# A change to a kernel

A Trainium2 kernel in Tile. Each change is traced through the code before it is run; then its result is given, and at the end why.

## The inputs

From the reference program:

~~~python
kernel_name = 'mk_gnn_resnorm_d2_gnn_r16_d9120f'
def setup_inputs(seed: int=0):
    np.random.seed(seed)
    _w = jnp.asarray
    def _rec_inputs():
        import jax
        import jax.numpy as jnp
        _gk = jax.random.key(seed)
        x = -0.0003713 + 1 * jax.random.normal(jax.random.fold_in(_gk, 1), (6250, 256), jnp.float32)
        src = jax.random.randint(jax.random.fold_in(_gk, 2), (100000,), 0, 6250, jnp.int32)
        dst = jnp.minimum((6250 * jax.random.uniform(jax.random.fold_in(_gk, 3), (100000,)) ** 2.0).astype(jnp.int32), 99999)
        _o = jnp.argsort(dst, stable=True)
        src = src[_o]
        dst = dst[_o]
        edge_type_8 = jax.random.randint(jax.random.fold_in(_gk, 12), (100000,), 0, 8, jnp.int32)
        return (x, src, dst, edge_type_8)
    x, src, dst, edge_type_8 = _rec_inputs()
    def _L0_gnn_setup():
        import jax, jax.numpy as jnp
        import numpy as np
        N, E, D, R, L = (3125, 15625, 256, 8, 3)
        key = jax.random.key(seed)
        k = jax.random.split(key, 7)
        scale = 1.0 / np.sqrt(D)
        x = jax.random.normal(k[0], (N, D), dtype=jnp.float32)
        edge_index = jax.random.randint(k[1], (2, E), 0, N, dtype=jnp.int64)
        edge_type = jax.random.randint(k[2], (E,), 0, R, dtype=jnp.int64)
        W_rel = jax.random.normal(k[3], (L, R, D, D), dtype=jnp.float32) * scale
        W_root = jax.random.normal(k[4], (L, D, D), dtype=jnp.float32) * scale
        bias = jax.random.normal(k[5], (L, D), dtype=jnp.float32) * 0.02
        return {'x': x, 'edge_index': edge_index, 'edge_type': edge_type, 'W_rel': W_rel, 'W_root': W_root, 'bias': bias}
    _L0_gnn_all = _L0_gnn_setup()
    _L0_gnn_in = {k: v for k, v in _L0_gnn_all.items() if k in ('W_rel', 'W_root', 'bias')}
    del _L0_gnn_all
    def _L1_gnn_setup():
        import jax, jax.numpy as jnp
        import numpy as np
        N, IN_CH, HEADS, OUT_CH, E = (3125, 256, 4, 64, 50000)
        key = jax.random.key(seed)
        k1, k2, k3, k4, k5 = jax.random.split(key, 5)
        x = jax.random.normal(k1, (N, IN_CH), dtype=jnp.float32)
        edge_index = jax.random.randint(k2, (2, E), 0, N, dtype=jnp.int64)
        bw = float(np.sqrt(6.0 / (IN_CH + HEADS * OUT_CH)))
        ba = float(np.sqrt(6.0 / (HEADS + OUT_CH)))
        weight = jax.random.uniform(k3, (IN_CH, HEADS * OUT_CH), jnp.float32, -bw, bw)
        attn_l = jax.random.uniform(k4, (HEADS, OUT_CH), jnp.float32, -ba, ba)
        attn_r = jax.random.uniform(k5, (HEADS, OUT_CH), jnp.float32, -ba, ba)
        return {'x': x, 'edge_index': edge_index, 'weight': weight, 'attn_l': attn_l, 'attn_r': attn_r}
    _L1_gnn_all = _L1_gnn_setup()
    _L1_gnn_in = {k: v for k, v in _L1_gnn_all.items() if k in ('weight', 'attn_l', 'attn_r')}
    del _L1_gnn_all
    return {'x': x, 'src': src, 'dst': dst, 'edge_type_8': edge_type_8, 'L0_gnn_W_rel': _L0_gnn_in['W_rel'], 'L0_gnn_W_root': _L0_gnn_in['W_root'], 'L0_gnn_bias': _L0_gnn_in['bias'], 'L1_gnn_weight': _L1_gnn_in['weight'], 'L1_gnn_attn_l': _L1_gnn_in['attn_l'], 'L1_gnn_attn_r': _L1_gnn_in['attn_r']}
~~~

## The kernel

This version passes the check below. Parts that the changes do not touch are left out, as marked.

~~~python
import math
from contextlib import ExitStack
from itertools import chain
import concourse.bass as bass
import concourse.tile as tile
from concourse import bass_isa, mybir
from concourse.bass import ds
from concourse.masks import make_identity
from concourse._compat import with_exitstack
F32 = mybir.dt.float32
I32 = mybir.dt.int32
BF16 = mybir.dt.bfloat16
# ... lines 13 to 16 left out
ALU = mybir.AluOpType
AX = mybir.AxisListType
PSUM = bass.MemoryType.PSUM
SP = mybir.EngineType.SP
DRAM = bass.MemoryType.DRAM
DVE = mybir.EngineType.DVE
P = 128
EPS = 1e-5
GT = 4
NS = (4, 3)
PAD = 32
MARGIN = 800
CHUNK = 64
HOTS = (128, 192, 192)
FIRST = 32
SELS = 6
# ... lines 33 to 39 stand in the diff
AHEAD = 4
ALL, BOTH, HEAD, HEAVY, MID, END = (0, 1, 2), (1, 2), (0,), (0, 3), (1,), (2,)
LEAD = 10
FILL = 5
GWIN = 256
GK = 8
GCW = 512
class Plan:
    def __init__(self, N, E, R):
        self.N, self.E = N, E
        self.NT = (N + P - 1) // P
        self.T = (E + P - 1) // P
        self.CH = (self.T + P - 1) // P
        self.W = []
        for c in range(self.CH * P // WB):
            f = min(1.0, (c + 1) * WB * P / E)
            step = 2.0 * N * f / E
            self.W.append(min(PAD, math.ceil(P * step + 5 * math.sqrt(P) * step + 2)))
        self.WMAX = max(self.W)
# ... lines 59 to 62 left out
        for c in range(max(HOTS) // CHUNK):
            a, b = (E * math.sqrt(n * CHUNK / N) for n in (c, c + 1))
            self.bands.append((max(0, math.floor((a - NEAR - P) / P)),
# ... lines 66 to 75 left out
    def skipped(self, hot):
        t = 0
        while self.hot_high(t) < hot - 0.01:
            t += 1
        return t - t % GT
    def order(self, th):
# ... lines 82 to 86 left out
        for i, g in enumerate(b):
            while k < len(a) and k * n <= i * len(a):
                seq.append((0, a[k]))
                k += 1
            seq.append((1, g))
# ... lines 92 to 97 left out
    def high(self, t):
        return max(self.N * ((P * (t + 1) + MARGIN) / self.E) ** 2, 127.0)
    def low(self, t):
        low = self.N * (max(0.0, P * t - MARGIN) / self.E) ** 2 - 1.0
        return max(low, self.base + 1.0) if t >= self.TH else low
    def touched(self, t):
        hi = self.high(t)
        return (max(0, math.floor((self.low(t) - 1) / P)),
# ... lines 106 to 121 left out
):
    nc = tc.nc
    N, D = x.shape
    E = src.shape[0]
    L, R = w_rel.shape[0], w_rel.shape[1]
    H, DH = attn_l.shape
    KC = D // P
    pl = Plan(N, E, R)
    NT, T, CH, WMAX = pl.NT, pl.T, pl.CH, pl.WMAX
    LAST = N - (NT - 1) * P
    assert R * WMAX * KC <= 512 and E >= NT * P and NT <= P and NT % GT <= 1
# ... lines 133 to 142 left out
def fast(tc, const, pl, x, xs, xb, src, dst, edge_type, w_rel, w_root, bias, weight,
         attn_l, attn_r, out, flag):
    nc = tc.nc
    N, D = x.shape
    E = src.shape[0]
    L, R = w_rel.shape[0], w_rel.shape[1]
    H, DH = attn_l.shape
    KC = D // P
    NT, T, CH, WMAX = pl.NT, pl.T, pl.CH, pl.WMAX
    KR = KC * R
    with ExitStack() as top:
        tab = top.enter_context(tc.tile_pool(name="tab", bufs=1))
# ... lines 155 to 161 left out
        w1x = tab.tile([P, KC, D + 2 * H], F32, name="w1x")
        altab = tab.tile([P, NT, H], F32, name="altab")
        al3 = tab.tile([P, 3, NT, H], BF16, name="al3")
        ga = tab.tile([P, NT, H], F32, name="ga")
        hif = tab.tile([P, NT], F32, name="hif")
        yT0 = tab.tile([P, KC, P], F32, name="yT0")
        A = tab.tile([P, NT, CHUNK * R], U8, name="A")
# ... lines 169 to 179 left out
        with tc.tile_pool(name="ps_p", bufs=2, space=PSUM) as ps_p:
# ... lines 181 to 183 left out
        hp = top.enter_context(tc.tile_pool(name="hp", bufs=1))
        with ExitStack() as s:
            wp = s.enter_context(tc.tile_pool(name="wp", bufs=1))
            sp = s.enter_context(tc.tile_pool(name="sp", bufs=1))
            xp = s.enter_context(tc.tile_pool(name="xp", bufs=3))
            ps_w = s.enter_context(tc.tile_pool(name="ps_w", bufs=4, space=PSUM))
            ps_d = s.enter_context(tc.tile_pool(name="ps_d", bufs=1, space=PSUM))
            ps_h = s.enter_context(tc.tile_pool(name="ps_h", bufs=2, space=PSUM))
# ... lines 192 to 194 left out
            keep = {}
# ... lines 196 to 200 left out
            fold_weights(tc, mp, w1x, weight, attn_l, attn_r)
# ... lines 202 to 210 left out
            with tc.manual_schedule():
                keep.update(
                    tick=[0], want=[HEAD], job=[], stored=[set() for _ in range(L)],
                    left=[h // CHUNK * KC * ((NT + GT - 1) // GT) for h in HOTS],
                    cleared=[[] for _ in range(L)], summed=[[] for _ in range(L)])
                for l in range(L):
# ... lines 217 to 221 left out
                    assert (1, 0) not in ready
                    ready[1, 0] = max(ready[1, 3] + 6, ready[1, 1] - 12 + 6 * (l == 0))
                    opn = layer(
                        tc, pl, l, l == L - 1, groups, ready, S, hold, A, hd, key1, edges, cnts, flag,
                        idx, key, pos, iota, iota16, ident, load_w, bias_b, x, xs, xb, eps, w1x, altab, y,
                        (al3, ga, hif, yT0, lane, dst, iota_p, ones), keep,
                        mp, op, xp, hp, ps_w, ps_d, ps_h, H)
        with tc.manual_schedule():
            attention(tc, pl, opn, A, ga, keep["att"], ident, eps, y, out, H)
def tables(tc, pl, ps_t, src, dst, edge_type, ident, idx, key, pos, iota, iota_p, lane, edges, hd,
           key1, iota16, hif, flag, R, H):
    nc = tc.nc
    E, NT, T, CH, WMAX = pl.E, pl.NT, pl.T, pl.CH, pl.WMAX
    TF = E // P
    with tc.tile_pool(name="prep", bufs=1) as prep:
# ... lines 237 to 245 left out
        nc.scalar.copy(iota, row)
        nc.scalar.copy(iota16, row[:, :NT * R])
        raw, flt = [], []
        for i, (a, eng) in enumerate(((src, nc.sync), (dst, nc.scalar), (edge_type, nc.sync))):
# ... lines 250 to 255 left out
            if TF < T:
                eng.dma_start(r[n:n + 1, CH - 1], a[E - P:E].unsqueeze(0))
# ... lines 258 to 262 left out
            raw.append(r)
            flt.append(prep.tile([P, CH, P], F32, name=f"flt{i}"))
        sf, df, tf = flt
        parts = [(max(0, CH - 2), CH)]
        while parts[-1][0]:
            parts.append((max(0, parts[-1][0] - 4), parts[-1][0]))
# ... lines 269 to 277 left out
        for b, w in enumerate(pl.W):
# ... lines 279 to 301 left out
        at = prep.tile([P, CH], F32, name="at")
# ... lines 303 to 322 left out
        for c0, c1 in parts:
            nc.vector.tensor_copy(df[:, c0:c1], raw[1][:, c0:c1])
            nc.scalar.copy(tf[:, c0:c1], raw[2][:, c0:c1])
            nc.vector.tensor_reduce(lo[:, c0:c1], df[:, c0:c1], AX.X, ALU.min)
            nc.vector.tensor_tensor(lo2[:, c0:c1], lo[:, c0:c1], base[:, c0:c1], ALU.max)
            nc.vector.tensor_tensor(
                sf[:, c0:c1], df[:, c0:c1],
                lo2[:, c0:c1].unsqueeze(2).to_broadcast([P, c1 - c0, P]), ALU.subtract)
# ... lines 331 to 342 left out
        ph = ps_t.tile([P, 4 * P], F32, name="pt")
        for c in range(2):
            nc.tensor.transpose(ph[:, c * P:(c + 1) * P], df[:, c], ident)
        nc.vector.tensor_copy(hd, ph[:, :pl.TC])
        masked = prep.tile([P, 64], F32, name="masked")
        for h, k, t0, t1 in (
# ... lines 349 to 351 left out
            m = masked[:, :t1 - t0]
            nc.vector.tensor_scalar(m, ph[:, t0:t1], float(h) - 0.5, None, op0=ALU.is_gt)
            nc.vector.scalar_tensor_tensor(k, key[:, t0:t1], 1.0, m, op0=ALU.add, op1=ALU.mult)
# ... lines 355 to 363 left out
        s2 = raw[0][:, :2]
        nc.vector.tensor_scalar(tail, s2, float(NT // GT * GT * P) - 0.5, None, op0=ALU.is_gt)
        nc.vector.tensor_scalar(hi_i, s2, 2, P - 1, op0=ALU.arith_shift_right, op1=ALU.bitwise_and)
        nc.vector.tensor_copy(lane_f, hi_i)
        nc.vector.tensor_scalar(hi_i, s2, P - 1, None, op0=ALU.bitwise_and)
# ... lines 369 to 373 left out
        nc.vector.tensor_scalar(hi_i, s2, 9, None, op0=ALU.arith_shift_right)
        nc.vector.tensor_copy(pl_f, hi_i)
        nc.vector.scalar_tensor_tensor(pk, pl_f, float(R * GT), pk, op0=ALU.mult, op1=ALU.add)
        nc.vector.tensor_scalar(hi_i, s2, GT - 1, None, op0=ALU.bitwise_and)
# ... lines 378 to 382 left out
        nc.vector.scalar_tensor_tensor(pk, pk, float(P), lane_f, op0=ALU.mult, op1=ALU.add)
# ... lines 384 to 390 left out
        nc.vector.tensor_reduce(hi, df, AX.X, ALU.max)
# ... lines 392 to 400 left out
        nc.vector.tensor_scalar(a, hi, float(DB) - 0.5, None, op0=ALU.is_gt)
# ... lines 402 to 409 left out
        for c, (t0, t1) in enumerate(pl.bands):
            if t0:
                nc.vector.tensor_scalar(a, hi, float(c * CHUNK) - 0.5, None, op0=ALU.is_gt)
                nc.vector.tensor_scalar(b, tn, float(t0) - 0.5, None, op0=ALU.is_lt)
# ... lines 414 to 424 left out
        nc.vector.tensor_reduce(tot, bad, AX.X, ALU.add)
# ... lines 426 to 428 left out
def fold_weights(tc, mp, w1x, weight, attn_l, attn_r):
    nc = tc.nc
    D = weight.shape[0]
    H, DH = attn_l.shape
    KC = D // P
    nc.sync.dma_start(w1x[:, :, :D], weight.rearrange("(k p) e -> p k e", p=P))
    for i, a in enumerate((attn_r, attn_l)):
# ... lines 436 to 439 left out
        nc.vector.tensor_tensor(pr, w1x[:, :, :D], ab.unsqueeze(1).to_broadcast([P, KC, D]),
                                ALU.mult)
        for k in range(KC):
            nc.vector.tensor_reduce(w1x[:, k, D + i * H:D + (i + 1) * H],
                                    pr[:, k].rearrange("p (h d) -> p h d", h=H), AX.X, ALU.add)
def layer(tc, pl, l, final, groups, ready, S, hold, A, hd, key1, edges, cnts, flag, idx, key, pos, iota,
          iota16, ident, load_w, bias_b, x, xs, xb, eps, w1x, altab, y, att, keep, mp, op, xp, hp, ps_w, ps_d,
          ps_h, H):
    nc = tc.nc
    N, D = x.shape
    KC = D // P
    R = S[0].shape[1] // KC
    NT = pl.NT
# ... lines 453 to 456 left out
    early_ones = A.rearrange("p j s -> p (j s)").bitcast(F32)
# ... lines 458 to 480 left out
    def places(i):
        f, g = groups[i]
        _, v = nc.values_load_multi_w_load_instructions(
# ... lines 484 to 498 left out
    def windows(i, msg, oh):
# ... lines 500 to 504 left out
        for n, (q, t) in enumerate(reversed(list(enumerate(g)))):
            if n % nb == 0:
                pb = ps_w.tile([P, 512], F32, name="pw")
            pw = pb[:, (n % nb) * KC * w:(n % nb + 1) * KC * w]
# ... lines 509 to 516 left out
    def add(i, wins, vals):
        f, g = groups[i]
        n = NS[f]
        W = pl.W[g[0] // WB]
        for q, t, pw in wins:
# ... lines 522 to 547 left out
    def turn(t, xT=None):
        pt = ps_w.tile([P, 512], F32, name="pw")
# ... lines 550 to 553 left out
        nc.scalar.copy(xT.rearrange("p k n -> p (k n)"), pt[:, :D])
# ... lines 555 to 562 left out
        at = (j % NS[f]) * P
        return S[f][:, :, at:at + P]
    def dense(f, j, xT):
# ... lines 566 to 568 left out
        if final and xT is not None:
            load_residual(j)
        going[f].append(j)
# ... lines 572 to 574 left out
        for k in range(KC):
            for r in range(R):
                i = nc.tensor.matmul(pd[:, :D], s[:, k * R + r], wr[:, k, r],
                                     start=(xT is None and k == r == 0), stop=(k == KC - 1 and r == R - 1))
                tc.add_to_no_dep_group(f"used{l}_{f}_{j}", i.ins)
# ... lines 580 to 582 left out
        done[f].append(j)
        fin.append((f, j, pd))
    cleared, summed = keep["cleared"][l], keep["summed"][l]
    def clear(f, j):
        if f == 1:
            cleared.append(j)
        if final and j - NS[f] < (min(late) if f == 0 else 0):
            return
        i = nc.scalar.memzero(cols(f, j))
        tc.add_to_no_dep_group(f"used{l}_{f}_{j}", i.ins)
    def finish(f, j, pd):
# ... lines 594 to 599 left out
        if not final:
# ... lines 601 to 608 left out
            nc.scalar.copy(hb[:, 1], rest)
            nc.sync.dma_start(xs[l + 1][j * P:j * P + n, :], h[:n])
            keep["stored"][l].add(j)
# ... lines 612 to 629 left out
        log.append((step[0], (j, yt)))
    def logits(j, yt):
        yT = turn(yt, yT0 if j == 0 else None)
        if step[0] >= SEL_AT - 2:
            n = len(opn)
            opn.append(j)
        else:
            pending.append(j)
        if j in opn:
            nc.vector.tensor_scalar(keep["att"][0][:, :, n], hif, float(j), None, op0=ALU.is_equal)
        yield
        yield
        pt = ps_w.tile([P, 512], F32, name="pw")
        at = 0 if j == 0 else H
        for k in range(KC):
            nc.tensor.matmul(pt[:, at:2 * H], yT[:, k], w1x[:, k, D + at:D + 2 * H],
                             start=(k == 0), stop=(k == KC - 1))
        if j == 0:
            keep["vd"] = xp.tile([P, H], F32, name="vd", bufs=1)
            nc.vector.tensor_copy(keep["vd"], pt[:, :H])
        if j in opn:
            thirds(keep["att"][1][:, opn.index(j)], pt[:, H:2 * H])
# ... lines 652 to 655 left out
    def thirds(o, v):
        n = v.shape[0]
        r = xp.tile([P, H], F32, name="third", bufs=1)
        nc.vector.tensor_copy(o[:, 0], v)
        nc.vector.tensor_tensor(r[:n], v, o[:, 0], ALU.subtract)
        nc.vector.tensor_copy(o[:, 1], r[:n])
        nc.vector.tensor_tensor(o[:, 2], r[:n], o[:, 1], ALU.subtract)
    def buffer(k, dtype, cols):
        return hp.tile([P, cols], dtype, name=f"u{k}", tag=f"u{k}")
    def build():
# ... lines 666 to 670 left out
        assert LAST == P or NT % B == 1
# ... lines 672 to 678 left out
        def load(m):
            rs, n, g, v, _, _ = place(m)
# ... lines 681 to 684 left out
        for m in range(len(blocks)):
# ... lines 686 to 689 left out
            nc.scalar.copy(z[:, :, 0], v)
            yield MID
            nc.vector.tensor_tensor(w, v, z[:, :, 0], ALU.subtract)
            nc.scalar.copy(z[:, :, 1], w)
# ... lines 694 to 698 left out
    def lists():
# ... lines 700 to 703 left out
        at = 2 * CUT * M + 4 * P
# ... lines 705 to 710 left out
        more = hp.tile([P, P], I32, name="more")
        nc.vector.memset(one, 1.0)
        nc.vector.memset(ints, 0)
        nc.vector.memset(more, 0)
        keep["ints"] = [ints, more, more]
        chunks = range(max(HOTS) // CHUNK)
        for chunk in chunks:
            LO, HI = pl.bands[chunk]
            pc = ps_h.tile([P, 512], F32, name="ph")
            for t0 in range(LO, HI, CUT):
                t1 = min(HI, t0 + CUT)
                o = (t0 - LO) // CUT % 2 * CUT * M
                c = room[:, o:o + (t1 - t0) * M].rearrange("p (t n) -> p t n", n=M)
                nc.vector.tensor_tensor(
                    c, iota[:, chunk * CHUNK:chunk * CHUNK + M].unsqueeze(1).to_broadcast([P, t1 - t0, M]),
                    hd[:, t0:t1].unsqueeze(2).to_broadcast([P, t1 - t0, M]), ALU.is_gt)
                yield
                for t in range(t0, t1):
                    nc.tensor.matmul(pc[0:1, :M], one, c[:, t - t0],
# ... lines 730 to 741 left out
            nc.vector.tensor_reduce(wrong[:, 0:1], space, AX.X, ALU.add)
            nc.vector.tensor_tensor(flag, flag, wrong[:, 0:1], ALU.add)
            yield
        for chunk in chunks:
            rows_, place = placed(chunk)
            for a in range(chunk * CHUNK, (chunk + 1) * CHUNK, 4):
                b = a - chunk * CHUNK
                _, v = nc.values_load_multi_w_load_instructions(
                    hs[chunk][0:1, b:b + 4], engines=[SP], min_val=0, max_val=pl.bands[chunk][1] * P,
                    skip_runtime_bounds_check_because="a number of edges of the first edge tiles")
                for n in range(a, a + 4):
                    g, p = divmod(place[n, 0], P)
                    nc.sync.dma_start(
                        keep["ints"][chunk][p:p + rows_[n], g * P:(g + 1) * P],
                        edges[ds(v[n - a], rows_[n] * P)].rearrange("(m k) -> m k", k=P))
                yield
            keep["listed"] = chunk
    def placed(chunk):
        nodes = range(chunk * CHUNK, (chunk + 1) * CHUNK)
        rows_ = {n: pl.rows_of(n) for n in nodes}
        place, at = {}, CHUNK if chunk == 2 else 0
# ... lines 763 to 768 left out
        assert at <= (2 * P if chunk == 0 else chunk * CHUNK)
        return rows_, place
    def pause(k):
        until = tick[0] + k
        while tick[0] < until:
            yield HEAD
    def count(chunk, pace=BOTH):
# ... lines 776 to 779 left out
        while keep.get("listed", -1) < chunk:
# ... lines 781 to 783 left out
        nc.vector.tensor_copy(ef, keep["ints"][chunk])
        yield from pause(1)
        pt = ps_w.tile([P, 512], F32, name="pw")
# ... lines 787 to 801 left out
        work = hp.tile([P, 4096], BF16, name="u2", tag="u2")
        most = hp.tile([P, max(1, len(many))], F32, name="most")
        def low_of(k):
            return work[:, (k % LOWS) * LOW * P:(k % LOWS + 1) * LOW * P].rearrange(
                "p (a b) -> p a b", b=P)
        def sel_of(m):
            o = LOWS * LOW * P + (m % SELS) * NT * R
            return work[:, o:o + NT * R]
        for m in range(len(pairs) + SELS - 2):
            if m < len(pairs):
                n, i = pairs[m]
                q = place[n, i]
                if (q // LOW) not in lows:
                    lows[q // LOW] = low_of(len(lows))
                    b = q // LOW * LOW
                    nc.vector.tensor_tensor(
                        lows[q // LOW], iota[:, :P].unsqueeze(1).to_broadcast([P, LOW, P]),
                        lanes[:, b:b + LOW].unsqueeze(2).to_broadcast([P, LOW, P]), ALU.is_equal)
# ... lines 820 to 822 left out
                made.append((n, i, lows[q // LOW][:, q % LOW], oh))
            if m >= SELS - 2:
                n, i, low, oh = made.pop(0)
                if i == 0:
                    pc = ps_h.tile([P, 512], F32, name="ph")
                nc.tensor.matmul(pc[:, :NT * R], low, oh, start=(i == 0), stop=(i == rows_[n] - 1))
                if i == rows_[n] - 1:
                    c = n - nodes[0]
                    nc.scalar.copy(A[:, :, c * R:(c + 1) * R],
                                   pc[:, :NT * R].rearrange("p (j r) -> p j r", r=R))
                    if n in many:
                        nc.vector.tensor_reduce(most[:, many.index(n):many.index(n) + 1],
                                                pc[:, :NT * R], AX.X, ALU.max)
            if m % 2:
                yield pace
        nc.sync.dma_start(cnts[chunk], A.rearrange("p j s -> p (j s)"))
# ... lines 839 to 841 left out
        nc.vector.tensor_reduce(over[:, 0:1], most, AX.X, ALU.max)
# ... lines 843 to 845 left out
        pc = ps_h.tile([P, 512], F32, name="ph")
# ... lines 847 to 849 left out
    def products(l):
        B = GT
        C = CHUNK * R
        assert C == 512
# ... lines 854 to 857 left out
        room = A.rearrange("p j s -> p (j s)")
        sums = [room[:, c * 4 * KC * C:(c + 1) * 4 * KC * C].bitcast(F32).rearrange(
            "p (k c) -> p k c", k=KC) for c in cs]
        at = len(cs) * 4 * KC * C
# ... lines 862 to 868 left out
        def stored(m):
            return keep["layer"] == l or keep["stored"][l - 1].issuperset(loads[m])
        def load(m):
            js = loads[m]
            assert stored(m)
            keep["loaded"] = tick[0]
# ... lines 875 to 880 left out
            if full:
                assert full in (1, GT)
                nc.sync.dma_start(t[:, :full], table[js[0] * P:(js[0] + full) * P, :].rearrange(
                    "(p t) d -> p t d", p=P))
        def split_rows(m):
            g = len(loads[m])
            t = ts.pop(m)
            keep["loaded"] = None
            top, rest = tops[m] = buffer(0, F32R, B * D), buffer(1, F32R, B * D)
            nc.scalar.copy(top[:, :g * D], t[:, :g].rearrange("p t d -> p (t d)"))
            nc.vector.tensor_tensor(rest[:, :g * D], t[:, :g].rearrange("p t d -> p (t d)"),
                                    top[:, :g * D], ALU.subtract)
        def cast(n):
# ... lines 894 to 896 left out
            nc.scalar.copy(cn[:, :g * C], kept[m % 2][:, c * B * C:c * B * C + g * C])
        def multiply(n, k):
            m, c = units[n]
            ph = ps_h.tile([P, 512], F32, name="ph")
            g = len(loads[m])
            for i in range(g):
                for part in tops[m]:
                    nc.tensor.matmul(
                        ph[:, :C], part[:, i * D + k * P:i * D + (k + 1) * P],
# ... lines 906 to 908 left out
            return ph
        def add_up(n, k, ph):
            m, c = units[n]
            o = sums[c][:, k]
            if m == 0:
                nc.vector.tensor_copy(o, ph[:, :C])
            else:
                nc.vector.tensor_tensor(o, o, ph[:, :C], ALU.add)
        load_counts(0)
        while not stored(0):
# ... lines 919 to 924 left out
        for n, (m, c) in enumerate(units):
            more = m + 1 < len(loads)
            yield HEAVY
            ph = multiply(n, 0)
            yield MID
            if c == 0 and more:
# ... lines 931 to 934 left out
            add_up(n, 0, ph)
            yield HEAVY
            ph = multiply(n, 1)
            yield MID
            if c == len(cs) - 2 and more:
                while not stored(m + 1):
                    yield HEAD
                load(m + 1)
            if c == len(cs) - 1 and more:
                split_rows(m + 1)
            yield END
            add_up(n, 1, ph)
            if c == len(cs) - 1 and keep["layer"] == l and not keep["late"]():
                yield HEAD
        while not {3, 4} <= set(keep["cleared"][l]):
# ... lines 950 to 956 left out
        keep["summed"][l].append(True)
        yield HEAD
    al3, ga, hif, yT0, lane, dst, iota_p, ones = att
    pending, opn = [], []
    def marks():
        B = GT
        lane_i = xp.tile([P, 1], I32, name="lane_i", bufs=1)
        lane_f = xp.tile([P, 1], F32, name="lane_f", bufs=1)
        nc.vector.tensor_copy(lane_i, iota_p)
        nc.vector.tensor_scalar(lane_i, lane_i, DB - 1, None, op0=ALU.bitwise_and)
        nc.vector.tensor_copy(lane_f, lane_i)
        for j in range(0, NT, B):
            n = min(B, NT - j) * P
            t = mp.tile([P, GT, 3 * D], BF16, name="msg").rearrange("p q d -> p (q d)")
            ints = t[:, :4 * B * P].bitcast(I32)
# ... lines 972 to 989 stand in the diff
            v = room[:, at[0]:at[0] + n]
            at[0] += n
            return v if dtype is F32 else v.bitcast(dtype)
        mask = piece(NT * OPEN).rearrange("p (t n) -> p t n", n=OPEN)
        v3 = piece(OPEN * 3 * H // 2, BF16).rearrange("p (n c h) -> p n c h", n=OPEN, c=3)
        vd3 = piece(3 * H // 2, BF16).rearrange("p (c h) -> p c h", c=3)
# ... lines 996 to 1001 stand in the diff
        yield
        nc.vector.tensor_tensor(hot, iota[:, :NT].unsqueeze(1).to_broadcast([P, NT, NT]),
                                hif.unsqueeze(2).to_broadcast([P, NT, NT]), ALU.is_equal)
        while step[0] < SEL_AT:
            yield
        assert not pending
        split3(nc, xp, al3.rearrange("p c j h -> p c (j h)"), altab.rearrange("p j h -> p (j h)"))
        B, todo = 4, []
        parts = [range(a, min(a + B, NT)) for a in range(0, NT, B)]
        for m in range(len(parts) + 1):
            for j0, n, pb in todo:
                sel = buffer(1, F32, GT * D)[:, :n * NT * H].rearrange("p (a j h) -> p a j h", a=n, h=H)
                nc.vector.tensor_tensor(
                    sel, pb[:, :n * NT * H].rearrange("p (a j h) -> p a j h", a=n, h=H),
                    hot[:, j0:j0 + n].unsqueeze(3).to_broadcast([P, n, NT, H]),
                    ALU.mult)
                nc.vector.tensor_reduce(ga[:, j0:j0 + n], sel.rearrange("p a j h -> p a h j"),
                                        AX.X, ALU.add)
            todo = []
            if m < len(parts):
                js = parts[m]
                for j0 in range(js[0], js[-1] + 1, 2):
                    n = min(2, js[-1] + 1 - j0)
                    pb = ps_w.tile([P, 512], F32, name="pw")
                    for u in range(n):
                        for c in range(3):
                            nc.tensor.matmul(
                                pb[:, u * NT * H:(u + 1) * NT * H],
                                low[:, (j0 + u) * P:(j0 + u + 1) * P],
                                al3[:, c].rearrange("p j h -> p (j h)"),
# ... lines 1032 to 1069 stand in the diff
        if f == 0 or j not in late:
            last[j] = (i, f)
    fetch = {}
    for j, (i, f) in last.items():
        fetch.setdefault(max(0, i - 5), []).append(j)
    early = {}
    for j, (i, f) in last.items():
        early.setdefault(max(0, i - 2), []).append(j)
    held, turned, xTs = {}, [], {}
    ohs = [onehot(i) for i in range(min(AHEAD, NG))]
    fin, log = [], []
    def jobs():
        yield from build()
        built.append(True)
        while tick[0] < FIRST:
# ... lines 1085 to 1089 left out
        while True:
            yield ()
    def light():
        waits = keep.get("loaded")
# ... lines 1094 to 1097 left out
    def work(place, free=False):
        if place in want[0] and (want[0] != HEAVY or free or light()):
            n = sum(left)
            want[0] = next(job)
            if sum(left) < n:
                spent[0] += HOT_US
    def length(i):
        g = groups[i][1]
        w = R * pl.W[g[0] // WB] / 2400
        return len(g) * KC * (3 * max(0.026, w) if split(i) else 4 * w)
    want, step, spent = keep["want"], [0], [0.0]
    keep["layer"], keep["late"] = l, late_hot
    last_step = ready[1, 0] - 6 - 6 * (l == 0)
    built = []
    if l == 0:
# ... lines 1113 to 1119 stand in the diff
    def close():
        for c in closing[:]:
# ... lines 1122 to 1134 stand in the diff
        spent[0] = max(spent[0], STEP * i)
        work(0)
        for j in sorted(fetch.get(i, []), reverse=True):
            held[j] = load_rows(j)
        if i < NG:
            msg = gather(i)
            vals = places(i)
        if i + AHEAD < NG:
            ohs.append(onehot(i + AHEAD))
        for f, j, pd in fin:
            closing.append(finish(f, j, pd))
        for _ in range(1 if i < NG else 3):
            close()
        for j, yt in [t for k, t in log if k <= i - 2]:
            closing.append(logits(j, yt))
            next(closing[-1], None)
        log = [(k, t) for k, t in log if k > i - 2]
        for f, j, pd in fin:
            clear(f, j)
        fin.clear()
        if i == 1 and l:
            weights.append(load_w(l))
        if i < NG:
            if i == 0 and l:
                for p in FILL * (0, 1, 2):
                    work(p, True)
            wins = windows(i, msg, ohs.pop(0))
            spent[0] += length(i)
        work(1)
        n = PIECE * max(1, len(turned)) if i < NG else KC * (R + 1)
        while turned and n > 0:
            spent[0] += DENSE_US
            if next(turned[0], False) is False:
                turned.pop(0)
                break
            n -= 1
        close()
        if i < NG:
            add(i, wins, vals)
        close()
# ... lines 1175 to 1180 stand in the diff
        for f, j in sorted((k for k, r in ready.items() if r == i), key=lambda k: -k[1]):
            fold(f, j)
            kept = f == 1 and j in late
            assert summed or f == 0 or j > 1
            turned.append(dense(f, j, None if kept else xTs.pop(j)))
    assert not (turned or fin or log or held or xTs or closing)
    assert summed and (not final or next(job) == ()) and next(prep, 0) == 0
    return opn
def layernorm(nc, pool, o, z, n, eps, tag):
    st = pool.tile([P, n, 6], F32, name=f"st_{tag}")
    mv = pool.tile([P, n, 2], F32, name=f"mv_{tag}")
    rs = pool.tile([P, n], F32, name=f"rs_{tag}")
    for t in range(n):
        nc.vector.bn_stats(st[:, t], z[:, t])
        nc.vector.bn_aggr(mv[:, t], st[:, t])
# ... lines 1196 to 1200 left out
def store(nc, out, o, j0, g):
    N = out.shape[0]
    NT = (N + P - 1) // P
# ... lines 1204 to 1210 left out
def softmax(nc, a, s, m, g, H):
    nc.vector.scalar_tensor_tensor(a, s, 0.01, s, op0=ALU.mult, op1=ALU.max)
    nc.vector.tensor_reduce(m, a, AX.X, ALU.max)
    nc.vector.tensor_tensor(a, a, m.unsqueeze(2).to_broadcast([P, g, H]), ALU.subtract)
    nc.scalar.activation(a, a, AF.Exp)
    nc.vector.tensor_reduce(m, a, AX.X, ALU.add)
    nc.vector.reciprocal(m, m)
    nc.vector.tensor_tensor(a, a, m.unsqueeze(2).to_broadcast([P, g, H]), ALU.mult)
def halves(A):
    v = A.rearrange("p j s -> p (j s)").bitcast(BF16)
    n = v.shape[1] // 2
    return v[:, :n], v[:, n:]
# ... lines 1223 to 1229 left out
def attention(tc, pl, opn, A, ga, att, ident, eps, y, out, H):
    nc = tc.nc
    NT = pl.NT
    D = y.shape[1]
    DH = D // H
    NL = len(opn)
    assert H * DB == P and NL <= OPEN
    mask, v3, xt = att
    low, high = halves(A)
# ... lines 1239 to 1243 left out
    with ExitStack() as s:
        q1 = s.enter_context(tc.tile_pool(name="q1", bufs=1))
        q2 = s.enter_context(tc.tile_pool(name="q2", bufs=2))
        q3 = s.enter_context(tc.tile_pool(name="q3", bufs=len(parts)))
        ps_2 = s.enter_context(tc.tile_pool(name="ps_2", bufs=5, space=PSUM))
        ps_3 = s.enter_context(tc.tile_pool(name="ps_3", bufs=2, space=PSUM))
        ygs = []
        for js in parts:
# ... lines 1252 to 1254 left out
            ygs.append(t)
# ... lines 1256 to 1258 left out
        for t0 in range(0, NT, U):
            g = min(U, NT - t0)
            pg = ps_2.tile([P, 512], F32, name="p2")
            for u in range(g):
                nc.tensor.matmul(pg[:, u * C:(u + 1) * C], low[:, (t0 + u) * P:(t0 + u + 1) * P],
# ... lines 1264 to 1266 left out
            nc.vector.tensor_tensor(
                sel[:, :g], pg[:, :g * C].rearrange("p (t n q) -> p t n q", t=g, n=NL),
                mask[:, t0:t0 + g, :NL].unsqueeze(3).to_broadcast([P, g, NL, 3 * H]), ALU.mult)
            nc.vector.tensor_reduce(sc[:, t0:t0 + g],
                                    sel[:, :g].rearrange("p t n (c h) -> p t h (n c)", h=H),
                                    AX.X, ALU.add)
        nc.vector.tensor_tensor(sc, sc, ga, ALU.add)
# ... lines 1274 to 1276 left out
        def spread(c):
            js = parts[c]
            ab = abs_[c] = q2.tile([P, G, H, DB], F32, name="ab")
            nc.scalar.copy(ab[:, :len(js)],
                           a[:, js[0]:js[-1] + 1].unsqueeze(3).to_broadcast([P, len(js), H, DB]))
        def turned(c):
            js, ab = parts[c], abs_.pop(c)
            pbs[c] = []
            for u0 in range(0, len(js), 4):
                pb = ps_2.tile([P, 512], F32, name="p2")
                for u in range(u0, min(u0 + 4, len(js))):
                    nc.tensor.transpose(pb[:, (u - u0) * P:(u - u0 + 1) * P],
                                        ab[:, u].rearrange("p h d -> p (h d)"), ident)
                pbs[c].append((u0, pb))
        def weighted(c):
# ... lines 1292 to 1294 left out
            for u0, pb in pbs.pop(c):
                n = min(4, g - u0)
                e = (js[0] + u0) * P
                nc.vector.tensor_tensor(bt[:, u0:u0 + n].rearrange("p n q -> p (n q)"),
                                        pb[:, :n * P], high[:, e:e + n * P], ALU.mult)
            po = pos[c] = ps_3.tile([P, 512], F32, name="p3")
            for u in range(g):
                nc.tensor.matmul(po[:, u * DH:(u + 1) * DH], bt[:, u], xt, start=True, stop=True)
        def summed(js, po, yg):
            g = len(js)
            z = yg[:, :g].rearrange("p g (h d) -> p g h d", h=H)
            nc.vector.tensor_tensor(
                z, z, po[:, :g * DH].rearrange("p (g d) -> p g d", d=DH).unsqueeze(2)
                .to_broadcast([P, g, H, DH]), ALU.add)
# ... lines 1309 to 1337 left out
        abs_, pbs, pos = {}, {}, {}
# ... lines 1339 to 1343 left out
        for c in range(n + 1):
# ... lines 1345 to 1349 left out
            if c < n:
                z = summed(parts[c], pos.pop(c), ygs[c])
# ... lines 1352 to 1359 left out
def general(tc, x, src, dst, edge_type, w_rel, w_root, bias, weight, attn_l, attn_r, out):
    nc = tc.nc
    N, D = x.shape
    E = src.shape[0]
    L, R = w_rel.shape[0], w_rel.shape[1]
    H, DH = attn_l.shape
    KC = D // P
    NT = (N + P - 1) // P
    NP = NT * P
# ... lines 1369 to 1372 left out
    assert TP * GK == E - NFB * EB
# ... lines 1374 to 1377 left out
    with ExitStack() as ctx:
# ... lines 1379 to 1405 left out
        with ExitStack() as s:
            idxp = s.enter_context(tc.tile_pool(name="gidxp", bufs=1))
            wp = s.enter_context(tc.tile_pool(name="gw", bufs=1))
            p2 = s.enter_context(tc.tile_pool(name="gp2", bufs=2))
            ps_t = s.enter_context(tc.tile_pool(name="gps_t", bufs=2, space=PSUM))
            ps_m = s.enter_context(tc.tile_pool(name="gps_m", bufs=3, space=PSUM))
            ps_w = s.enter_context(tc.tile_pool(name="gps_w", bufs=2, space=PSUM))
# ... lines 1413 to 1423 left out
            with tc.tile_pool(name="gprep", bufs=1) as prep:
# ... lines 1425 to 1438 left out
                nc.vector.tensor_reduce(mm[:, 0], tmp, AX.X, ALU.max)
                nc.vector.tensor_reduce(mm[:, 1], rel, AX.X, ALU.max)
# ... lines 1441 to 1445 left out
                nc.vector.tensor_tensor(
                    rel, rel, mx[:, 0].unsqueeze(2).to_broadcast([P, NB, GK]), ALU.subtract)
# ... lines 1448 to 1492 left out
            def edges():
                with tc.For_i(0, NB) as b:
                    more = nc.values_load(more_i[0:1, ds(b, 1)], min_val=0, max_val=NP // GWIN)
# ... lines 1496 to 1506 left out
                    with tc.For_i(0, more + 1) as i:
                        at = nc.s_assert_within(lo + i * GWIN, 0, NP - 1)
                        oh = p2.tile([P, GK, GWIN], F32, name="goh")
                        nc.vector.tensor_tensor(
                            oh, iota.unsqueeze(1).to_broadcast([P, GK, GWIN]),
                            rb.unsqueeze(2).to_broadcast([P, GK, GWIN]), ALU.is_equal)
                        pw = ps_w.tile([P, KC, GWIN], F32, name="gpw")
                        for o in range(KC):
                            for k in range(GK):
                                nc.tensor.matmul(pw[:, o], msg[:, k, o * P:(o + 1) * P], oh[:, k],
                                                 start=(k == 0), stop=(k == GK - 1))
                        nc.vector.tensor_tensor(agg[:, :, ds(at, GWIN)], agg[:, :, ds(at, GWIN)],
                                                pw, ALU.add)
# ... lines 1520 to 1531 left out
        q2 = ctx.enter_context(tc.tile_pool(name="gq2", bufs=2))
        ps_a = ctx.enter_context(tc.tile_pool(name="gps_a", bufs=2, space=PSUM))
# ... lines 1534 to 1540 left out
        for i, a in enumerate((src, dst)):
# ... lines 1542 to 1546 left out
            nc.sync.dma_start(ei[NT - 1:NT, :LAST], a[(NT - 1) * P:N].unsqueeze(0))
# ... lines 1548 to 1551 left out
        for j in range(NT):
# ... lines 1553 to 1560 left out
            ph = ps_a.tile([P, KC, P], F32, name="gph")
            for k in range(KC):
                nc.tensor.transpose(ph[:, k], hT[:, k], ident)
            nc.vector.tensor_tensor(z[:, 0], xin[:, 0], ph.rearrange("p k d -> p (k d)"), ALU.add)
            layernorm(nc, q2, y[:, j:j + 1], z, 1, eps, "ga")
# ... lines 1566 to 1569 left out
            nc.scalar.copy(yT, py)
# ... lines 1571 to 1574 left out
            nc.scalar.copy(tb[:, :D], px)
            pr = q2.tile([P, 2, D], F32, name="gpr")
            al = q2.tile([P, H], F32, name="gal")
            nc.vector.tensor_tensor(pr, tb[:, :D].unsqueeze(1).to_broadcast([P, 2, D]), attn,
                                    ALU.mult)
            nc.vector.tensor_reduce(al, pr[:, 0].rearrange("p (h d) -> p h d", h=H), AX.X, ALU.add)
            nc.vector.tensor_reduce(tb[:, D:], pr[:, 1].rearrange("p (h d) -> p h d", h=H),
                                    AX.X, ALU.add)
            nc.sync.dma_start(tab[j * P:j * P + rows, :], tb[:rows])
            nc.sync.dma_start(tab_l[j * P:j * P + rows, :], al[:rows])
        for j in range(NT):
            gx = q2.tile([P, 1, TW], F32, name="ggx")
            ga = q2.tile([P, 1, H], F32, name="gga")
# ... lines 1588 to 1590 left out
            nc.gpsimd.indirect_dma_start(
                out=ga[:, 0, :], out_offset=None, in_=tab_l,
# ... lines 1593 to 1596 left out
            nc.vector.tensor_tensor(sc, ga, gx[:, :, D:], ALU.add)
            softmax(nc, a, sc, m, 1, H)
            pd = q2.tile([P, 1, H, DH], F32, name="gpd")
# ... lines 1600 to 1612 left out
def kernel(**inputs):
# ... lines 1614 to 1619 left out
    for name in _INS:
        a = _np.ascontiguousarray(inputs[name])
        arrays[f"in_{name}_dram"] = a
        args.append(nc.dram_tensor(f"in_{name}_dram", a.shape, mybir.dt.from_np(a.dtype),
                                   kind="ExternalInput").ap())
    shape = inputs["x"].shape
    args.append(nc.dram_tensor("out_0_dram", shape, F32, kind="ExternalOutput").ap())
# ... lines 1627 to 1630 left out
~~~

## The check

Each version is built for the chip and then run in the instruction-level simulator with its race detector on. The run must end, and the outputs must be finite and agree with the reference within bounds. A version can fail by a data race, a semaphore race, a deadlock, NaN or inf, wrong values, a read of memory that it has not written, or a refusal by the build. The simulator fills memory that was never written with NaN and refuses most reads of bytes that still belong to an earlier tile. Tile gives a tile its slot at its first write; tiles of one tag take their slots in the order in which the code first writes them, while other ready work may be reordered; a deadlock over slots is found when the kernel is built. The race detector takes semaphore waits and drains, with what follows from them, as order. Queue order serves between TensorE's matmuls and transposes, except in the row-tile case below; on another engine it does not order a compute instruction's write after an earlier compute instruction's read, whatever the distance. It also counts as data races, when nothing orders them, two engines on one PSUM bank and 32-partition quadrant, reads included; two matmuls from different row tiles of one tiling mode into one bank and quadrant; and two Pool instructions in which different Q7 cores both read or both write the same 16 partitions, the cores being counted from each operand's start partition. A wait on an engine's compute instruction covers its earlier compute instructions. Most reads of SBUF or PSUM bytes last written under another tensor's name are refused, padding included.

## Change 1, to the kernel above

~~~diff
--- before.py
+++ after.py
@@ -33,7 +33,7 @@
 LOWS = 3
 NEAR = 450
 DB = 32
-PREP_AT, SEL_AT, OPEN = 151, 156, 6
+SEL_AT, OPEN = 153, 6
 PIECE = 6
 WB = 32
 STEP, SLACK, HOT_US, DENSE_US, TURN_US = 5.0, 3.0, 1.9, 0.432, 0.45
@@ -972,18 +972,52 @@
             for k, v in enumerate((lane, dst)):
                 nc.sync.dma_start(ints[:, k * n:(k + 1) * n],
                                   v[j * P:j * P + n].partition_broadcast(P))
-            for _ in range(3):
-                yield
+            yield
             for k, v in enumerate((iota_p, lane_f)):
                 o = t[:, (4 + k) * B * P:(4 + k) * B * P + n]
                 nc.vector.tensor_scalar(o, ints[:, k * n:(k + 1) * n], v, None, op0=ALU.is_equal)
                 nc.sync.dma_start(ones[k, :, j * P:j * P + n], o)
+            for _ in range(5):
                 yield
+    def destinations():
+        DH, W = D // H, KC * P
+        vd3, xt, s2, work = keep["more"]
+        low, high = halves(A)
+        while "vd" not in keep:
             yield
-            yield
+        yp = work[:, :H * (W + DB)]
+        nc.vector.memset(yp, 0.0)
+        for k in range(KC):
+            nc.scalar.copy(
+                yp.rearrange("p (h q) -> p h q", q=W + DB)[:, :, k * P:k * P + DB],
+                yT0[:, k, :DB].unsqueeze(1).to_broadcast([P, H, DB]))
+        thirds(vd3[:DB], keep["vd"][:DB])
+        yield
+        pz = ps_w.tile([P, 512], F32, name="pw")
+        for h in range(H):
+            for k in range(KC):
+                nc.tensor.matmul(pz[:, :DH], yp[:, h * W + k * P:h * W + (k + 1) * P],
+                                 w1x[:, k, h * DH:(h + 1) * DH],
+                                 start=(h == 0 and k == 0), stop=(h == H - 1 and k == KC - 1))
+        half = (NT + 1) // 2
+        pbs = []
+        for t0 in (0, half):
+            pb = ps_w.tile([P, 512], F32, name="pw")
+            g = min(half, NT - t0)
+            for u in range(g):
+                nc.tensor.matmul(pb[:, u * 3 * H:(u + 1) * 3 * H], high[:, (t0 + u) * P:(t0 + u + 1) * P],
+                                 vd3.rearrange("p c h -> p (c h)"), start=True, stop=True)
+            pbs.append((t0, g, pb))
+        yield
+        nc.scalar.copy(xt, pz[:, :DH])
+        for t0, g, pb in pbs:
+            nc.vector.tensor_reduce(
+                s2[:, t0:t0 + g], pb[:, :g * 3 * H].rearrange("p (t c h) -> p t h c", c=3, h=H),
+                AX.X, ALU.add)
+        keep["s2"] = s2
     def prepare():
         low, high = halves(A)
-        DH, W = D // H, KC * P
+        DH = D // H
         room, work = buffer(2, F32, 2048), buffer(3, F32, 2048)
         at = [0]
         def piece(n, dtype=F32):
@@ -996,6 +1030,7 @@
         xt, s2 = piece(DH), piece(NT * H).rearrange("p (t h) -> p t h", h=H)
         hot = piece((NT * NT + 1) // 2, BF16)[:, :NT * NT].rearrange("p (t j) -> p t j", j=NT)
         keep["att"] = mask, v3, xt
+        keep["more"] = vd3, xt, s2, work
         for k, o in enumerate((low, high)):
             nc.sync.dma_start(o[:, :NT * P], ones[k])
         nc.vector.memset(vd3, 0.0)
@@ -1032,38 +1067,9 @@
                                 start=(c == 0), stop=(c == 2))
                     todo.append((j0, n, pb))
                 yield
-        while "vd" not in keep:
+        while "s2" not in keep:
             yield
-        yp = work[:, :H * (W + DB)]
-        nc.vector.memset(yp, 0.0)
-        for k in range(KC):
-            nc.scalar.copy(
-                yp.rearrange("p (h q) -> p h q", q=W + DB)[:, :, k * P:k * P + DB],
-                yT0[:, k, :DB].unsqueeze(1).to_broadcast([P, H, DB]))
-        thirds(vd3[:DB], keep["vd"][:DB])
-        yield
-        pz = ps_w.tile([P, 512], F32, name="pw")
-        for h in range(H):
-            for k in range(KC):
-                nc.tensor.matmul(pz[:, :DH], yp[:, h * W + k * P:h * W + (k + 1) * P],
-                                 w1x[:, k, h * DH:(h + 1) * DH],
-                                 start=(h == 0 and k == 0), stop=(h == H - 1 and k == KC - 1))
-        half = (NT + 1) // 2
-        pbs = []
-        for t0 in (0, half):
-            pb = ps_w.tile([P, 512], F32, name="pw")
-            g = min(half, NT - t0)
-            for u in range(g):
-                nc.tensor.matmul(pb[:, u * 3 * H:(u + 1) * 3 * H], high[:, (t0 + u) * P:(t0 + u + 1) * P],
-                                 vd3.rearrange("p c h -> p (c h)"), start=True, stop=True)
-            pbs.append((t0, g, pb))
-        yield
-        nc.scalar.copy(xt, pz[:, :DH])
-        for t0, g, pb in pbs:
-            nc.vector.tensor_reduce(
-                s2[:, t0:t0 + g], pb[:, :g * 3 * H].rearrange("p (t c h) -> p t h c", c=3, h=H),
-                AX.X, ALU.add)
-        nc.vector.tensor_tensor(ga, ga, s2, ALU.add)
+        nc.vector.tensor_tensor(ga, ga, keep["s2"], ALU.add)
         yield
     last = {}
     for (f, j), i in ready.items():
@@ -1113,7 +1119,7 @@
         keep["job"].append(jobs())
         keep["side"] = lists()
     job = keep["job"][0]
-    prep = prepare() if final else iter(())
+    prep, dests = (prepare(), destinations()) if final else (iter(()), iter(()))
     if final:
         nc.vector.memset(altab, 0.0)
     closing = []
@@ -1122,13 +1128,12 @@
             if next(c, True):
                 closing.remove(c)
     for i in range(NG + 5):
-        ahead = i >= PREP_AT
-        assert not final or not ahead or summed
+        ahead = final and summed
         if ahead:
             next(prep, None)
         step[0] = i
         tick[0] += 1
-        if final and i == 8:
+        if final and i == 30:
             keep["side"] = marks()
         if l or i >= 4:
             next(keep["side"], None)
@@ -1175,6 +1180,7 @@
         work(2)
         if ahead:
             next(prep, None)
+            next(dests, None)
         for j in sorted(early.get(i, []), reverse=True):
             xTs[j] = turn(held.pop(j))
             spent[0] += TURN_US
~~~

### Trace

1. The hunks in order.
 - Constants: `PREP_AT` (151) goes, and `SEL_AT` drops from 156 to 153. `OPEN` stays 6.
 - `marks`: one yield between load and compare where there were three, then five after the two stores. It uses the `msg` tag and DRAM `ones`.
 - `destinations()`: holds the old tail of `prepare` (`yp`, `vd3`, `pz`, two `pb` of tag `pw`, `xt`, `s2`).
 - `prepare`: publishes `keep["more"]`, waits for `keep["s2"]`, and adds it to `ga`.
 - Driver: `dests` is created, `ahead = final and summed`, `marks` starts at step 30 instead of 8, and `next(dests, None)` comes after the second `next(prep, None)`.

2. Marks: are all of `ones` written before `prepare` loads them? NT = 49 and B = 4 give 13 trips. Each trip now has 1 + 5 = 6 yields, 78 in all, starting at step 30. The last store is issued at about step 30 + 12*6 + 1 = 103. The old form had 3 + 2 + 2 = 7 yields from step 8, so it stored last near step 96. `prepare` starts only after `summed`, which follows `while not {3, 4} <= set(keep["cleared"][l])`.

3. When does that happen? The hot limit of 192 nodes skips about 128 of 782 edge tiles. About 654 tiles remain, so NG is about 164. Destination tile 3 begins at edge 100000*sqrt(384/6250), about 24800, or edge tile 193. That is 65 tiles above the skipped part, or 16 groups of stream 1. With the streams interleaved for most of the order, it is some 20 steps before the end, near step 144. The exact order is in left-out lines, but the estimate is far beyond 103. The stores precede the loads in the code, and Tile tracks the DRAM dependency and waits on full DMA completion.

4. Marks shapes. The last trip has n = 128. In full trips, `ints` takes 1024 int32 = 2048 bf16 columns. The comparisons use columns 2048 to 3071 of 4*768 = 3072. Nothing overlaps, and the `msg` slot is held for fewer steps than before. The compare may now stall on its load, which costs time only.

5. Can `prepare` start too late for `keep["att"]`? The old assertion required `summed` at the top of step 151. The job's progress depends on `tick`, `left`, `stored`, `cleared` and `spent`, among others, none of which this diff alters. So `prepare` starts at 151 at the latest. Logits that open a tile need `step[0] >= SEL_AT - 2` = 151, and they run after the `next(prep, None)` at the top of that step. `keep["att"]` exists by then.

6. Can it start too early and spoil A, `u2` or `u3`? `summed` is appended at the end of `products`, after which its only statement is `yield HEAD`. `ahead` is evaluated at the top of an iteration, so `prepare` begins an iteration later than the append at the soonest. Printed later uses of `sums`, `kept` and `tops` are all inside `products`. Folds of tiles 0 and 1 assert `summed`, and in the old order they could already come after A was overwritten. Lines around `fold` and the use of `early_ones` are left out and stay open.

7. Does `assert not pending` hold at 153? The last pending logits are created in step 150. Creation runs to the first yield, the next `close()` reaches the second, and the following `close()` does the matmul. Both closes lie in step 150. Even one hidden yield would end in 151. The gap of two steps to `SEL_AT` is the same as before.

8. How many tiles are opened? Opening now starts at 151 instead of 154, and index n must stay below 6 in `keep["att"][0][:, :, n]`. Stream 1 contributes 0, 1 and perhaps 2. Stream 0 finishes a destination tile every seven steps or so, giving about three. The estimate is five or six. The exact `ready` table is in left-out lines, so this bound is tight but not shown broken.

9. `destinations` first reads `keep["more"]`. Its first `next` follows two `next(prep)` calls in the same step, and `prepare` sets `more` before its first yield. `vd3` is cleared there too. The loop `while "vd" not in keep` precedes every use of `yT0` and `vd`, so each is written under its own name first. `high` was loaded from `ones[1]` in `prepare`.

10. Do `work` and `room` collide with the selection now interleaved? `piece` takes from `room`: 294 + 36 + 6 + 64 + 196 + 1201 = 1797 of 2048. `yp` needs 4*288 = 1152 of 2048 in `work`. The selection's `sel` is in `u1`. `hot` and `s2` are separate pieces. The `third` and `vd` tiles have single slots with in-order writes, so Tile only adds waits.

11. PSUM slots: `pz` and two `pb` now live a whole step, from the end of one to the end of the next, whereas they lived half a step before. Meanwhile `windows` and logits take `pw` tiles, with four slots in all. Is that a cycle? At W = 26 one window takes 2*8*26 = 416 columns. If `nb` is 512 over that, four tiles of a group take four slots. Those four already exist in the passing version. The readers of `pz` and `pb` (`nc.scalar.copy(xt, ...)` and `tensor_reduce`) depend only on their own matmuls, so they do not need the blocked tile's data. A cycle would need strict issue order under `manual_schedule`. It remains a residual risk.

12. PSUM sharing: the matmuls in each `pb` write disjoint columns with `start=True`, each group complete at once. The Trainium skill's PSUM page says a `first_mm` clears written-bits but not data, so finished groups keep their values. `pz` is a single group of eight matmuls. The code is unchanged in form, and engine sharing of a bank is ordered by Tile.

13. Do the generators end? Selection has 13 yields at two per step, so from 153 it is done near 160. Tile 0 becomes ready about 151, its `vd` comes near 158, and `destinations` ends two steps later. `keep["s2"]` is then set, and the next top-of-step `prep` adds it into `ga`. The loop runs to NG + 4, about 168, and `next(prep, 0) == 0` then holds. `ga` is wholly written by the selection first, and the sum is the same as before. If `s2` finishes first, its bytes in `room` are untouched until read.

14. Weighing: no printed line gives a race, an unwritten read or a wrong sum. The riskiest new access is the extra opened tile in `mask`. The next is `pz` and the `pb` pair held for a step, which is closed by readers that need nothing newer. A removed `PREP_AT` used in an unseen line would also break the build, but its printed use was replaced. The forecast is that the version passes, with the count against `OPEN` and the `pw` slots as the main doubts.

Verdict before the run: it passes the check (chance of passing: 77 in 100).

### Result

The version deadlocked.

~~~text
DeadlockException: Deadlock detected!
Tile pw_38104 (needed by I-38105, InstMatmult from kernel.py::1063) is waiting for a slot of tag 'pw' (without tag= or offset=, a tile's tag is its name) of pool 'ps_w' (bufs=4); all of that tag's slots are held by pw_38031, pw_38040, pw_38066, pw_38097.
If the tiles on a line above must be live at the same time, raise bufs= for their tag or give some of them another tag.
  line 1633, in kernel: with tile.TileContext(nc) as tc:
~~~

## Trying a fix

The blocked matmul (line 1063) is the selection's in `prepare`. Counting one number per tile and instruction, pw_38031 is `pz` (8 matmuls), pw_38040 and pw_38066 are the two `pb` of `destinations` (25 and 24 matmuls), and pw_38097 is the selection's first `pb` (6 matmuls). Its second, pw_38104, needs a fifth slot of four. The new `next(dests, None)` stops at the second yield with three tiles unread, and the next step's `next(prep, None)` takes two more. The three readers come only at that step's end, likely behind Vector and Scalar work that waits for later matmuls on the stalled TensorE queue. Formerly one generator did both in turn. The repair must leave no `destinations` tile unread over a yield; reading each at once keeps the overlap and the pool's size.

~~~diff
--- before.py
+++ after.py
@@ -1000,6 +1000,6 @@
                                  w1x[:, k, h * DH:(h + 1) * DH],
                                  start=(h == 0 and k == 0), stop=(h == H - 1 and k == KC - 1))
+        nc.scalar.copy(xt, pz[:, :DH])
         half = (NT + 1) // 2
-        pbs = []
         for t0 in (0, half):
             pb = ps_w.tile([P, 512], F32, name="pw")
@@ -1008,8 +1008,4 @@
                 nc.tensor.matmul(pb[:, u * 3 * H:(u + 1) * 3 * H], high[:, (t0 + u) * P:(t0 + u + 1) * P],
                                  vd3.rearrange("p c h -> p (c h)"), start=True, stop=True)
-            pbs.append((t0, g, pb))
-        yield
-        nc.scalar.copy(xt, pz[:, :DH])
-        for t0, g, pb in pbs:
             nc.vector.tensor_reduce(
                 s2[:, t0:t0 + g], pb[:, :g * 3 * H].rearrange("p (t c h) -> p t h c", c=3, h=H),
~~~

Each of the three tiles is now read right after its matmuls, so none outlives its `next(dests, None)`. With the selection's two unread tiles and one of these at a time, three slots suffice even in code order. `xt` and `s2` keep their values and `s2` is published one step sooner, always after the reductions. What remains is the earlier selection's two tiles beside the `windows` tiles, as in the passing version, and the unproved count against `OPEN`; both look less likely to fail than to hold. Chance of passing: 82 in 100.

The patched version passed the check.

The run confirms that the slot fault is gone on the unchanged pool; the patched version was not run on a chip. The patch cures the fault for the check. It gives up the step between the matmuls and their readers, but keeps `destinations` beside the selection. Two wordings of the try are loose. `destinations` stops at its third printed `yield`, after `pbs`, which is the second outside its waiting loop. That the repair "must leave no" tile unread is not shown: the run shows that leaving none is enough, not that it is needed.

## Why change 1 failed

A `pw` slot comes free only when the tile's last reader has run, and that reader must reach the head of its own engine's queue. The Trainium skill's PSUM page gives the ScalarE and VectorE queues as strict FIFO, with matmuls in program order. The message names the tiles that hold the slots, but not what keeps their readers back. That part is inferred from the order of the driver's calls, and some of the lines of the functions they call are left out.

Before the change the destination block followed the selection loop inside `prepare`, so the selection's pair had been read before `pz` was taken.

On a chip. The build stops while the instructions are being ordered, so no program exists and nothing reaches a chip.

The trace in hindsight. Step 11 went wrong. It saw that `pz` and two `pb` live across a step, but set them only against `windows` and logits. It left out the tiles, up to two, that the selection loop of `prepare` carries over its yield for `for j0, n, pb in todo`. Step 13 already gave the overlap itself: selection until near 160, `vd` near 158.

Step 14 closed the risk on readers that "need nothing newer". What their own matmuls need is not the whole test, since a reader can be stuck behind other work in its engine's queue.

Step 6 is false too: `ahead = final and summed` binds the list, so an append during the step makes the later `if ahead:` true in that same step. The first sentence about the calls in step 9 fails for the same reason: in such a step only one `next(prep, None)` comes before the first `next(dests, None)`. That one call still sets `keep["more"]` before its first yield, so the read is safe. The patched version keeps that line and passes.

The doubt in step 8 about `OPEN` did not come true, since the patched version has the same `SEL_AT` and `OPEN`.

To carry over. When a block is split out of one generator into another that runs beside it, add up the tiles of each tag that both hold across their yields and those that the driver's other calls take meanwhile, in the order of the driver's calls, against `bufs`. Count a tile as held until its reader can run in its own engine's order.
